# A change to a kernel

A Trainium2 kernel in raw Bass. Each change is traced through the code before it is run; then its result is given, and at the end why.

## The inputs

From the reference program:

~~~python
kernel_name = 'mk_gnn_ffn_d1_gnn_r8_e6a30b'
~~~

The reference program's inputs, by name, type and shape:

~~~text
x: float32 [6250, 256]
src: int32 [200000]
dst: int32 [200000]
L0_gnn_W: float32 [256, 256]
L0_gnn_b: float32 [256]
L0_ffn_W_gat: float32 [256, 16]
L0_ffn_att_src: float32 [4, 4]
L0_ffn_att_dst: float32 [4, 4]
L0_ffn_b_gat: float32 [16]
L0_ffn_ln_gamma: float32 [16]
L0_ffn_ln_beta: float32 [16]
L0_ffn_W1: float32 [4, 256, 512]
L0_ffn_b1: float32 [4, 512]
L0_ffn_W2: float32 [4, 512, 256]
L0_ffn_b2: float32 [4, 256]
L0_ffn_edge_index: int32 [2, 131072]
~~~

## The kernel

This version passes the check below. Parts that the changes do not touch are left out, as marked.

~~~python
import concourse.bass as bass
from concourse import mybir
from concourse.alu_op_type import AluOpType as ALU
from contextlib import ExitStack
F32 = mybir.dt.float32
BF16 = mybir.dt.bfloat16
I32 = mybir.dt.int32
ACT = mybir.ActivationFunctionType
AX = mybir.AxisListType
P = 128
KEY_BIAS = 0x10000000
FIELD = 0x1FFF
# ... lines 13 to 56 left out
PLANS = {"first": sort_plan(FIRST_W, True), "second": sort_plan(SECOND_W, True), "route": sort_plan(ROUTE_W, False)}
WIDTHS = {"first": FIRST_W, "second": SECOND_W, "route": ROUTE_W}
TURNS = {net: [s for s in PLANS[net][0] if s[0] == "turn"] for net in PLANS}
def gnn_ffn_kernel(nc, x, src, dst, gnn_W, gnn_b, W_gat, att_src, att_dst, b_gat, ln_gamma, ln_beta,
# ... lines 61 to 64 left out
    EXP, _, HID = W1.shape
    HEADS = att_src.shape[0]
    FEAT = HEADS * EXP
    ROW = FEAT + 2 * HEADS
    DX = D + ROW
    WX = DX + ROW
    NX = DX + 6
    KC = D // P
    FC = HID // P
    NB = -(-N // P)
    NBP = NB + 1
    TAIL = N - (NB - 1) * P
    CHUNKS = 2
    RAW_W = (500, 1101)
    MORE = 64
    C_E = (P * RAW_W[0], P * 1024 + MORE * (RAW_W[1] - 1024))
    C_COUNTED = (C_E[0], P * RAW_W[1])
    C_W = (FIRST_W, SECOND_W)
    assert sum(C_E) == E1
    WIN = 2
# ... lines 85 to 90 left out
    C_WINS = [-(-e // G) for e in C_E]
    C_STEPS = [w + NB - 1 for w in C_WINS]
    WIN_FROM, STEP_FROM = (0, C_WINS[0]), (0, C_STEPS[0])
    WINS, STEPS = sum(C_WINS), sum(C_STEPS)
    halves = lambda n: [(0, n)] if n <= 300 else [(0, n // 2), (n // 2, n)]
    STEP_PARTS = [halves(n) for n in C_STEPS]
# ... lines 97 to 101 left out
    HQ = 10
    DIGITS_FROM, DIGITS_END = 64, 24
    ROUTE_MARKS = 98
    MARKS = NB
    GG = EXP - 1
    CHT = 4
    NCH = NB // CHT
    REST = NB - NCH * CHT
    GW = -(-(E2 + P * MARKS) // (P * GG * NCH))
    HCOLS = E2_W
    TG = (E2 + P * MARKS) // P
    LAST_W = TG - GW * (GG * NCH - 1)
# ... lines 114 to 119 stand in the diff
    ctx = ExitStack()
    with ctx:
        dram = lambda n, s, d=F32: nc.dram_tensor(n, s, d, kind="Internal").ap()
        brow_d = dram("brow_d", (3, WX), BF16)
        keys2_d = dram("keys2_d", (P * ROUTE_W,), I32)
        h_d = dram("h_d", (NBP * P, DX))
        xT_d = dram("xT_d", (P, NBP, KC * P))
        tab_d = dram("tab_d", (P * NBP, ROW))
        y_d = dram("y_d", (NB * P, EXP, D))
        sums_d = dram("sums_d", (P * TG, ROW))
        def sb(name, shape, dt=F32):
            return ctx.enter_context(nc.sbuf_tensor(name, shape, dt))
        def sem(name):
            return ctx.enter_context(nc.semaphore(name))
        BLOCKS = {net: -(-WIDTHS[net] // P) for net in WIDTHS}
        T_W = {net: BLOCKS[net] * P for net in WIDTHS}
        SORT_AREA = max(2 * T_W["route"] + 2 * E2_W + FIRST_W * 2 + 2 * RAW_W[1] + C_STEPS[1] + 2 * HCOLS + STEPS, 11460)
        big = sb("big", [P, NBP * NX + SORT_AREA])
        nodes = big[:, 0:NBP * NX]
        nodes3 = nodes.rearrange("p (n c) -> p n c", c=NX)
        node_stats = nodes3[:, :, DX:NX]
        o = NBP * NX
# ... lines 142 to 148 left out
        edge_rows = big[:, raw_at:raw_at + 2 * FIRST_W + 2 * RAW_W[1]]
        ROWS_AT = (0, 2 * FIRST_W)
        rows_raw, cols_raw = [], []
        for c in range(CHUNKS):
            rows_raw.append(big[:, o:o + RAW_W[c]].bitcast(I32))
            cols_raw.append(big[:, o + (FIRST_W, RAW_W[1])[c]:o + (FIRST_W, RAW_W[1])[c] + RAW_W[c]].bitcast(I32))
            o += 2 * (FIRST_W, RAW_W[1])[c]
        tile_rows = [edge_rows[:, ROWS_AT[c]:ROWS_AT[c] + C_W[c]] for c in range(CHUNKS)]
        tile_cols = [edge_rows[:, ROWS_AT[c] + (FIRST_W, RAW_W[1])[c]:ROWS_AT[c] + (FIRST_W, RAW_W[1])[c] + C_W[c]].bitcast(I32)
                     for c in range(CHUNKS)]
        block_over = big[:, o:o + C_STEPS[1]]
        o += C_STEPS[1]
# ... lines 161 to 164 left out
        assert o <= NBP * NX + SORT_AREA
        area = [NBP * NX]
        def over(*shape):
            size = 1
            for d in shape:
# ... lines 170 to 172 left out
            if len(shape) == 1:
                return columns
            if len(shape) == 2:
                return columns.rearrange("p (a b) -> p a b", a=shape[0])
            return columns.rearrange("p (a b c) -> p a b c", a=shape[0], b=shape[1])
        edge_ring = over(GG, GW, ROW)
        head_row = over(ROW)
        gat_slot = over(GG, GW).bitcast(I32)
        b_first, b_in, b_reset = over(GW), over(GW), over(GW)
        e_blk = over(GW, HEADS)
        m_run = over(GW + 1, HEADS)
        expo = over(GW, 2 * HEADS)
        keep = over(GW, HEADS)
# ... lines 186 to 193 left out
        nsum = over(NB, ROW)
# ... lines 195 to 199 left out
        assert area[0] <= NBP * NX + SORT_AREA
        gathered = sb("gathered", [P, RING, WIN, DX])
        flat = gathered[:, :, :, :].rearrange("p r t c -> p (r t c)")
# ... lines 203 to 211 stand in the diff
        wraw = flat[:, 8 * D + 4 * DX:10 * D + 4 * DX].rearrange("p (k c) -> p k c", k=KC)
        wt = flat[:, 10 * D + 4 * DX:10 * D + 4 * DX + KC * WX].rearrange("p (k c) -> p k c", k=KC)
# ... lines 214 to 217 left out
        ident = sb("ident", [P, P])
        iota_c = sb("iota_c", [P, P])
# ... lines 220 to 222 left out
        bits = sb("bits", [P, 1], I32)
        sign = sb("sign", [P, 1])
# ... lines 225 to 232 stand in the diff
        ring_tab = late[32:33, 0:STEPS].bitcast(I32)
        node_tab = late[64:65, 0:STEPS].bitcast(I32)
# ... lines 235 to 237 left out
        assert 2 * STEPS + LAY_MAX <= CHT * KC * P + NBP * ROW
        xc = late[:, 0:CHT * KC * P].rearrange("p (n c) -> p n c", n=CHT)
        table = late[:, CHT * KC * P:].rearrange("p (n f) -> p n f", f=ROW)
# ... lines 241 to 247 left out
        IDX_W = GW * GG * NCH
        flags = sb("flags", [P, IDX_W + 2 * (TG + 1)])
        edge_idx = flags[:, 0:IDX_W].bitcast(I32)
# ... lines 251 to 256 stand in the diff
        brow = mid[0:1, 1216:1216 + 2 * WX].rearrange("p (a c) -> p a c", a=2)
        brow_parts = late[0:1, 0:3 * WX // 2].bitcast(BF16).rearrange("p (a c) -> p a c", a=3)
# ... lines 259 to 261 left out
        wg = sb("wg", [P, KC, ROW])
# ... lines 263 to 270 left out
        tails_t = step_iota[0:NS, 0:4 * P].rearrange("p (a c) -> p a c", a=4)
# ... lines 272 to 275 left out
        SPILL_PARTS = [(a, min(a + BANK_NODES, NB), at) for a, at in zip(range(0, NB, BANK_NODES), (6, 7, 0))]
        head_node = sb("head_node", [P, 2])
        head_i = sb("head_i", [P, 3], I32)
        ps = ctx.enter_context(nc.psum_tensor("ps", [P, 8 * 512], F32))
        bank = lambda b: ps[:, b * 512:(b + 1) * 512]
        h_banks = [ps[:, b * 512:(b + 2) * 512].rearrange("p (t c) -> p t c", t=2) for b in (2, 6)]
        ps_step = [bank(2 + j)[:, 0:DX] for j in range(PRING)]
# ... lines 283 to 288 stand in the diff
                S[name] = sem(name)
            return S[name]
        raw_in, w_in, w2_in = [s("raw_in0"), s("raw_in1")], s("w_in"), s("w2_in")
# ... lines 292 to 313 left out
        xn2_ready, xn2_turned, xT2_ready = s("xn2_ready"), s("xn2_turned"), s("xT2_ready")
        xT_stored = [s("xT_stored0"), s("xT_stored1")]
        wg_ready, wg_summed = s("wg_ready"), s("wg_summed")
# ... lines 317 to 322 stand in the diff
        head_in, block_steps, block_expo, block_exp, block_summed = (
            s("head_in"), s("block_steps"), s("block_expo"), s("block_exp"), s("block_summed"))
        block_stored = [s(f"block_stored{g}") for g in range(GG)]
# ... lines 326 to 353 left out
        UNITS = NBP // 2
# ... lines 355 to 368 left out
        stat_tiles = lambda gap: range(min(STAT_FIRST + STAT_TILES * gap, NBP), min(STAT_FIRST + STAT_TILES * (gap + 1), NBP))
        NORM_PARTS = X_PARTS
        VAR_GAP = {-(-(NORM_PARTS[m + 1] - STAT_FIRST) // STAT_TILES): m for m in (1, 2)}
        COST = {"low": 1.37, "high": 1.35, "flip": 0.5, "lay": 1.2, "tiles": 5.0, "keys": 4.0, "save": 0.3, "flags": 9.0}
        def place(entries, first, last):
            total = sum(COST.get(entry[0], 0.7) for _, entry in entries)
            where, at, spent = [], first, 0.0
            for net, entry in entries:
                at = max(at, first + int((last - first - 8) * spent / total))
# ... lines 378 to 401 left out
        for at, net, entry in SIDE:
# ... lines 403 to 412 left out
        def upper_halves(net, which):
# ... lines 414 to 416 left out
            rest = max(width - whole - d, 0)
# ... lines 418 to 433 left out
        def _(sp):
# ... lines 435 to 445 left out
            for q, a in enumerate((att_src, att_dst)):
                sp.dma_start(att[:, q, :], a.rearrange("(o h) e -> o (h e)", o=1).to_broadcast([P, FEAT])).then_inc(wg_in, 16)
# ... lines 448 to 451 left out
            for raw, edges in ((rows_raw[1], src), (cols_raw[1], dst)):
                split = C_E[0] + P * 1024
                sp.dma_start(raw[:, 0:1024], edges[C_E[0]:split].rearrange("(p t) -> p t", p=P)).then_inc(raw_in[1], 16)
                sp.dma_start(raw[0:MORE, 1024:RAW_W[1]], edges[split:E1].rearrange("(p t) -> p t", p=MORE)).then_inc(raw_in[1], 16)
# ... lines 456 to 458 left out
            for q, a in enumerate((b_gat, ln_gamma, ln_beta)):
                sp.dma_start(gpar[:, q, :], a.rearrange("(o f) -> o f", o=1).to_broadcast([P, FEAT])).then_inc(w2_in, 16)
# ... lines 461 to 478 left out
            def note_window(i, j):
                sp.wait_ge(rows_in[j], 32 * i + 32)
                sp.sem_inc(landed, 1)
            def free_window(w):
                steps = sp.value_load(free_tab[0:1, bass.ds(w, 1)], min_val=1, max_val=STEPS)
                sp.wait_ge(step_done, steps)
                sp.sem_inc(slot_free, 1)
# ... lines 486 to 509 left out
            sp.dma_start(tab_d.rearrange("(p n) f -> p n f", p=P), table[:, :, :]).then_inc(table_stored, 16)
            def store_xT(u, par):
                sp.wait_ge(xT2_ready, u + 1)
                sp.dma_start(xT_d[:, bass.ds(2 * u, 2), :], xT[:, par, :].rearrange("p (t c) -> p t c", t=2)).then_inc(xT_stored[par], 16)
# ... lines 514 to 519 left out
            def load_chunk(start, tiles):
                sp.dma_start(xc[:, 0:tiles, :], xT_d[:, bass.ds(start, tiles), :]).then_inc(xc_in, 16)
            def expert_outputs(i, start, tiles, next_start, blocks):
                for e in range(EXP):
                    if e == EXP - 1 and next_start is not None:
                        sp.wait_ge(up_done, (i + 1) * EXP * FC)
                        load_chunk(next_start, CHT)
                    sp.wait_ge(y_copied, EXP * i + e + 1)
                    sp.dma_start(y_d[bass.ds(start * P, tiles * P), e, :].rearrange("(n p) c -> p n c", p=P),
                                 yst[:, e % 2, 0:tiles, :]).then_inc(y_stored[e % 2], 16)
                    if blocks and e < GG:
                        k = (i - 1) * GG + e
                        width = LAST_W if next_start is None and e == GG - 1 else GW
                        sp.wait_ge(block_summed, k + 1)
                        sp.dma_start(sums_d.rearrange("(p t) f -> p t f", p=P)[:, bass.ds(k * GW, width), :],
                                     edge_ring[:, e, 0:width, :]).then_inc(block_stored[e], 16)
            load_chunk(NCH * CHT, REST)
            expert_outputs(0, NCH * CHT, REST, 0, False)
            with sp.Fori(1, NCH) as i:
                expert_outputs(i, (i - 1) * CHT, CHT, i * CHT, True)
            expert_outputs(NCH, (NCH - 1) * CHT, CHT, None, True)
            for e in range(2):
                sp.wait_ge(y_stored[e], 16 * (NCH + 1) * EXP // 2)
            def load_final(q, j):
                sp.dma_start(fin_slot[j].rearrange("p t e c -> p t (e c)"),
                             y_d[bass.ds(q * 2 * P, 2 * P), :, :].rearrange("(t p) e c -> p t (e c)", p=P)).then_inc(fin_in[j], 16)
# ... lines 546 to 560 left out
        def _(pool):
            nc.gpsimd.memset(nodes[:, (NB - 1) * NX:NBP * NX], 0.0).then_inc(consts, 1)
            nc.gpsimd.memset(ident[:, :], 0.0).then_inc(consts, 1)
            nc.gpsimd.memset(tri[:, :], 1.0).then_inc(consts, 1)
            pool.wait_ge(consts, 3)
            nc.gpsimd.affine_select(out=ident[:, :], in_=ident[:, :], compare_op=ALU.not_equal, fill=1.0, base=0,
                                    pattern=[[-1, P]], channel_multiplier=1).then_inc(consts, 1)
            nc.gpsimd.affine_select(out=tri[:, :], in_=tri[:, :], compare_op=ALU.is_ge, fill=0.0, base=0,
                                    pattern=[[1, P]], channel_multiplier=-1).then_inc(consts, 1)
            nc.gpsimd.memset(ones[:, :], 1.0).then_inc(consts, 1)
            nc.gpsimd.memset(zero_bf[:, :], 0.0).then_inc(consts, 1)
            nc.gpsimd.iota(iota_i[:, :], [[0, 1]], base=0, channel_multiplier=1).then_inc(consts, 1)
            nc.gpsimd.iota(iota_c[:, :], [[1, P]], base=0, channel_multiplier=0,
# ... lines 574 to 580 stand in the diff
                           allow_small_or_imprecise_dtypes=True).then_inc(consts, 1)
            nc.gpsimd.memset(ones_bf[:, :], 1.0).then_inc(consts, 1)
            def normalise(u):
# ... lines 584 to 606 left out
            for c in range(CHUNKS):
                pool.wait_ge(tiles_ready, c + 1)
                for w in range(C_WINS[c]):
# ... lines 610 to 612 left out
                    for t in range(WIN):
                        at = WIN * w + t
                        nc.gpsimd.indirect_dma_start(
                            gathered[:, n % RING, t, :], None, h_d[:, :],
                            bass.IndirectOffsetOnAxis(ap=tile_cols[c][:, at:at + 1], axis=0)).then_inc(rows_in[n % RING], 16)
            pool.wait_ge(table_stored, 16)
            pool.wait_ge(slot_ready, 1)
            nc.gpsimd.indirect_dma_start(
                head_row, None, tab_d[:, :], bass.IndirectOffsetOnAxis(ap=head_i[:, 0:1], axis=0)).then_inc(head_in, 16)
            def gather_block(i, g, width, first):
                pool.wait_ge(slot_ready, GG * i + g + 2)
                if not first:
                    pool.wait_ge(block_stored[g], 16 * i)
                pool.sem_inc(gathers_begun, 1)
                for q in range(width):
                    nc.gpsimd.indirect_dma_start(
# ... lines 629 to 640 stand in the diff
            for m in range(2):
                for n in range(NODE_PARTS[m], NODE_PARTS[m + 1]):
                    nc.gpsimd.indirect_dma_start(
                        nsum[:, n, :], None, sums_d[:, :],
                        bass.IndirectOffsetOnAxis(ap=end_idx[:, n:n + 1], axis=0)).then_inc(node_sums_in[m], 16)
        @block.scalar
        def _(act):
            turns_done = [0]
            def turn_copies(net, cur, way):
# ... lines 650 to 652 left out
                if net == "first":
                    nc.scalar.activation(to[:, 0:256], bank(0)[:, 0:256], ACT.Copy).then_inc(turn_copied, 1)
                    return
                nc.scalar.activation(to[:, 0:512], bank(0), ACT.Copy)
                act.wait_ge(turned, 2 * turns_done[0])
                nc.scalar.activation(to[:, 512:1024], bank(1), ACT.Copy)
                left = WIDTHS[net] - 1024
                if way == "F":
                    nc.scalar.activation(to[:, 1024:1024 + left], bank(7)[:, 0:left], ACT.Copy).then_inc(turn_copied, 1)
                else:
                    nc.scalar.activation(to[0:left, 1024:1152], bank(7)[0:left, 0:P], ACT.Copy).then_inc(turn_copied, 1)
            steps_seen = [0]
            def shade(net, turned_before, which):
# ... lines 666 to 670 left out
                for to, frm in upper_halves(net, which):
                    last = nc.scalar.activation(to, frm, ACT.Copy)
                last.then_inc(shaded, 1)
            def count_signs(q):
                c, b = divmod(q, NBP)
                if q == 0 or q == NBP:
# ... lines 677 to 680 left out
                nc.scalar.activation(junk[:, 0:RAW_W[c]], rows_raw[c], ACT.Sign, bias=thr[:, b:b + 1],
# ... lines 682 to 686 left out
            def copy_xT(u):
# ... lines 688 to 690 left out
                nc.scalar.activation(xT[:, u % 2, :], bank(4 + u % 2), ACT.Copy).then_inc(xT_ready, 1)
            def copy_h(u):
# ... lines 693 to 697 left out
                nc.scalar.activation(hst[:, par, :, :], h_banks[par][:, :, 0:DX], ACT.Copy).then_inc(h_copied, 1)
# ... lines 699 to 709 left out
            nc.scalar.activation(wt[:, :, DX:WX], wg[:, :, :], ACT.Copy).then_inc(wt_copied, 1)
# ... lines 711 to 736 left out
            def rows_of_step(k):
# ... lines 738 to 741 left out
                if starts_load(k):
                    n = load_count(k)
                    rows_at[:] = nc.values_load_multi_w_load_instructions(
                        row_tab[0:1, k:k + n], engines=(mybir.EngineType.Activation,), min_val=0, max_val=ROWS_AT[1] + C_W[1] - WIN,
                        skip_runtime_bounds_check_because="the table holds clamped columns")[1]
                nc.scalar.activation(step_rows[:, k % ROWS_RING, :], edge_rows[:, bass.ds(rows_at[k - load_start(k)], WIN)], ACT.Copy).then_inc(rows_ready, 1)
            def digit(q):
                if q >= HQ:
                    act.wait_ge(digit_done, q + 1 - HQ)
                nc.scalar.activation(oh_hi[:, q % HQ, :], digit_axis[:, 0:64], ACT.Sign, bias=dig_hi[:, q:q + 1])
                nc.scalar.activation(oh_lo[:, q % HQ, :], digit_axis[:, :], ACT.Sign, bias=dig_lo[:, q:q + 1]).then_inc(digit_ready, 1)
# ... lines 753 to 758 left out
            for k in range(STEPS):
# ... lines 760 to 770 left out
                if RING <= k < RING + NBP:
                    count_signs(NBP + k - RING)
            act.wait_ge(var_ready, 1)
            nc.scalar.activation(std[:, :], mv[:, :, 1], ACT.Sqrt).then_inc(std_ready, 1)
            def copy_xT2(u, par, first):
# ... lines 776 to 778 left out
                nc.scalar.activation(xT[:, par, :], bank(4 + par), ACT.Copy).then_inc(xT2_ready, 1)
            for par in range(2):
                copy_xT2(par, par, True)
            with act.Fori(1, UNITS // 2) as i:
# ... lines 783 to 789 stand in the diff
                        if not (first and e < 2):
# ... lines 791 to 796 stand in the diff
                    nc.scalar.activation(yst[:, e % 2, 0:tiles, :].rearrange("p n c -> p (n c)"),
                                         ps[:, 1024:1024 + tiles * D], ACT.Copy).then_inc(y_copied, 1)
                    if blocks and e < GG:
# ... lines 800 to 807 stand in the diff
                part = slice(NODE_PARTS[m], NODE_PARTS[m + 1])
                act.wait_ge(share_expo, m + 1)
                nc.scalar.activation(shares[:, :, part, :], shares[:, :, part, :], ACT.Exp).then_inc(share_exp, 1)
# ... lines 811 to 815 left out
                for k in (range(EARLY_TILES), range(EARLY_TILES, len(PE_TILES)))[m]:
                    if k >= DIAGS:
                        act.wait_ge(fin_mul, k - DIAGS + 1)
                    for e in range(EXP):
                        last = nc.scalar.activation(diags[:, k % DIAGS, e, :], ident[:, :], ACT.Copy, scale=gate[:, e, PE_TILES[k]:PE_TILES[k] + 1])
                    last.then_inc(diag_ready, 1)
        @block.tensor
        def _(pe):
            pe.wait_ge(consts, 4)
            pe.wait_ge(w_in, 48)
            for k in range(KC):
                for m in range(KC):
                    last = nc.tensor.transpose(bank(7)[:, (k * KC + m) * P:(k * KC + m + 1) * P],
                                               wraw[:, m, k * P:(k + 1) * P], ident[:, :])
# ... lines 830 to 832 left out
            for m in range(KC):
                last = nc.tensor.matmul(bank(6)[:, 0:ROW], ones[:, :], wg[:, m, :], start=(m == 0), stop=(m == KC - 1))
            last.then_inc(wg_summed, 1)
            pe.wait_ge(wg_ready, 2)
            for k in range(KC):
                for m in range(KC):
                    nc.tensor.matmul(bank(6)[:, k * ROW:(k + 1) * ROW], wraw[:, m, k * P:(k + 1) * P], wg[:, m, :],
                                     start=(m == 0), stop=(m == KC - 1))
            for m in range(KC):
                last = nc.tensor.matmul(bank(6)[0:1, KC * ROW:(KC + 1) * ROW], bcol[:, m:m + 1], wg[:, m, :], start=(m == 0), stop=(m == KC - 1))
            last.then_inc(wt_turned, 1)
            pe.wait_ge(wt_copied, 1)
            def turn_x(u, par, ready, turned_x, first, until):
# ... lines 846 to 848 left out
                for t in range(2 * KC):
                    last = nc.tensor.transpose(bank(4 + par)[:, t * P:(t + 1) * P], xn[:, par, t * P:(t + 1) * P], ident[:, :])
                last.then_inc(turned_x, 1)
            def multiply_h(u, par, first):
# ... lines 853 to 855 left out
                for t in range(2):
                    o = h_banks[par][:, t, 0:WX]
                    for k in range(KC):
                        at = (t * KC + k) * P
# ... lines 860 to 863 left out
            def turn(net, cur, way, lay=None):
# ... lines 865 to 869 left out
                width, blocks = WIDTHS[net], BLOCKS[net]
                order = [0, 1, 2, 3] if net == "first" else [0, 1, 2, 3, 8, 4, 5, 6, 7]
                first = 2 if net == "first" else 4
                for n, b in enumerate(order):
# ... lines 874 to 876 left out
                    rows = min(P, width - b * P)
# ... lines 878 to 883 left out
            def lay_steps(c, n):
# ... lines 885 to 892 left out
                if stage == 0:
                    pe.wait_ge(sums_ready, (c + 1) * NBP)
                    nc.tensor.matmul(tab[0:NB, 0:1], signsum[:, c, 0:NB], ones[:, 0:1], start=True, stop=True)
                    nc.tensor.matmul(tab[0:NB, 1:2], signsum[:, c, 1:NBP], ones[:, 0:1], start=True, stop=True).then_inc(count_done, 1)
# ... lines 897 to 919 left out
            def step(k):
# ... lines 921 to 928 left out
                for t in range(WIN):
                    last = nc.tensor.matmul(ps_step[k % PRING], onehot[:, k % RING, t, :], flat[:, bass.ds(slot + t * DX, DX)],
                                            start=(t == 0), stop=(t == WIN - 1))
                last.then_inc(step_done, 1)
            def digit(q):
                pe.wait_ge(digit_ready, q + 1)
                nc.tensor.matmul(ps_hist, oh_lo[:, q % HQ, :], oh_hi[:, q % HQ, :], start=False, stop=False).then_inc(digit_done, 1)
# ... lines 936 to 949 left out
            turn_x(1, 1, xn2_ready, xn2_turned, True, None)
            with pe.Fori(1, UNITS // 2) as i:
# ... lines 952 to 958 stand in the diff
                    for f in range(FC):
                        if not (first and e == 0 and f < 2):
                            pe.wait_ge(act_done, (i * EXP + e) * FC + f - 1)
                        for k in range(KC):
# ... lines 963 to 968 stand in the diff
                    for n in range(tiles):
                        y = ps[:, 1024 + n * D:1024 + (n + 1) * D]
                        for f in range(FC):
# ... lines 972 to 980 stand in the diff
            last.then_inc(tails_turned, 1)
            pe.wait_ge(runs_ready, 1)
            nc.tensor.transpose(bank(5)[:, 0:NS], run_s[:, 0:P], ident[0:NS, 0:NS])
            nc.tensor.transpose(bank(5)[:, NS:2 * NS], run_m[:, 0:P], ident[0:NS, 0:NS]).then_inc(runs_turned, 1)
            pe.wait_ge(spill_ready, 1)
            for a, b, at in SPILL_PARTS:
                last = nc.tensor.matmul(bank(at)[:, 0:(b - a) * NC], spill_lo, spill_hi[:, a:b, :].rearrange("p n f -> p (n f)"),
# ... lines 988 to 990 left out
            for k, n in enumerate(PE_TILES):
# ... lines 992 to 996 left out
                for e in range(EXP):
                    last = nc.tensor.matmul(bank(k % HELD)[:, 0:D], diags[:, k % DIAGS, e, :], fin_slot[q % FR][:, t, e, :],
# ... lines 999 to 1001 left out
        def _(dve):
            V = nc.vector
            n = [0]
            def done(ins):
                n[0] += 1
                ins.then_inc(vec, 1)
                dve.wait_ge(vec, n[0])
            turns_done, shades = [0], [0]
            def shaded_step(net, which):
# ... lines 1011 to 1015 left out
                for hi, thi in upper_halves(net, (kind, 1 - cur, d)):
                    at = frm[:, 0:T_W[net] if kind == "low" else width // (2 * d) * 2 * d]
                    if len(thi.shape) == 3:
                        whole = at.shape[1]
                        lo = at.rearrange("p (b s d) -> p b s d", s=2, d=d)[:, :, 0, :]
                        tlo = to[:, 0:whole].rearrange("p (b s d) -> p b s d", s=2, d=d)[:, :, 0, :]
                    else:
                        whole = at.shape[1]
                        lo, tlo = frm[:, whole:whole + thi.shape[1]], to[:, whole:whole + thi.shape[1]]
# ... lines 1025 to 1076 left out
            def turn_begin():
                dve.sem_inc(sort_ready, 1)
# ... lines 1079 to 1085 left out
            def layer_stats():
                dve.wait_ge(stats_in, C_STEPS[1] + 1)
# ... lines 1088 to 1091 left out
                dve.sem_inc(var_ready, 1)
# ... lines 1093 to 1098 left out
            V.memset(rows_raw[1][MORE:P, 1024:RAW_W[1]], 0x3FFF).then_inc(consts, 1)
# ... lines 1100 to 1118 left out
            def chunk_tiles(c):
                net = ("first", "second")[c]
                at = PLANS[net][1]
# ... lines 1122 to 1127 left out
                dve.sem_inc(tiles_ready, 1)
            def lay_steps(c, n):
# ... lines 1130 to 1137 left out
                if stage == 0:
# ... lines 1139 to 1148 left out
                    dve.sem_inc(steps_ready, 1)
                    done(V.tensor_scalar(split_all[0:NB, :], ones[0:NB, :], small[0:NB, 5:6], None, ALU.mult))
                elif stage == 1:
                    done(V.tensor_copy(small[0:NB, 4:5], tab[0:NB, 2:3]))
                    done(V.tensor_scalar(block_over[0:NB, 0:C_STEPS[c]], step_iota[0:NB, 0:C_STEPS[c]], small[0:NB, 4:5], None, ALU.is_ge))
                    dve.sem_inc(steps_ready, 1)
                elif stage == 2:
                    V.tensor_scalar(block_base[:, k], tab[:, 0:b - a], float(P), None, ALU.mult)
                    done(V.tensor_scalar(node_tab[:, k], tab[64:65, 0:b - a], float(NX), None, ALU.mult))
                    dve.sem_inc(steps_ready, 1)
                elif stage == 3:
# ... lines 1160 to 1170 left out
                    dve.sem_inc(steps_ready, 1)
                else:
# ... lines 1173 to 1178 left out
                    dve.sem_inc(steps_ready, 1)
                    if b == C_WINS[c]:
                        dve.sem_inc(tab_ready, 1)
# ... lines 1182 to 1224 left out
            for at, which in enumerate(FIRST_STEPS):
                if at == 16:
                    dve.wait_ge(x_in[0], 16)
                    done(tile_stats(range(STAT_FIRST)))
                    for b in range(STAT_FIRST):
                        last = V.bn_aggr(mv[:, b, :], stats[:, b, :])
                    done(last)
                    variances(0)
                if at == 20:
                    attention_weights()
                if at == 23:
                    centre_weights()
                if at == 24:
# ... lines 1238 to 1251 left out
            V.tensor_scalar(last_row[:, :], ones[:, :], ident[:, P - 1:P], None, ALU.mult)
            V.tensor_scalar_add(digit_axis[:, :], iota_c[:, :], 0.5).then_inc(digits_in, 1)
# ... lines 1254 to 1265 left out
            def route_flags():
# ... lines 1267 to 1271 left out
                V.tensor_copy(head_node[:, :], head_i[:, 1:3])
                V.tensor_scalar_min(head_i[:, 0:1], head_i[:, 0:1], N - 1)
                done(V.tensor_scalar_min(edge_idx[:, 0:TG], edge_idx[:, 0:TG], N - 1))
# ... lines 1275 to 1280 stand in the diff
                V.tensor_copy(inside[:, :], key2)
                done(V.tensor_scalar(starts[:, :], key2, -1.0, 1.0, ALU.mult, ALU.add))
            def spread(k):
# ... lines 1284 to 1286 left out
                V.scalar_tensor_tensor(out=onehot[:, k % RING, :, :], in0=ps_iota.unsqueeze(1).to_broadcast([P, WIN, P]),
                                       scalar=block_base[:, k:k + 1],
                                       in1=step_rows[:, k % ROWS_RING, :].unsqueeze(2).to_broadcast([P, WIN, P]),
                                       op0=ALU.add, op1=ALU.is_equal).then_inc(onehot_ready, 1)
            nodes_at, last_col = [None], [None]
            def block_stats(k):
                dve.wait_ge(step_added, k + 1)
                V.bn_stats(nodes[:, bass.ds(last_col[0] + DX, 6)], nodes[:, bass.ds(last_col[0], D)]).then_inc(stats_in, 1)
            def add_step(k):
# ... lines 1296 to 1298 left out
                if starts_load(k):
                    n = load_count(k)
                    nodes_at[:] = nc.values_load_multi_w_load_instructions(
                        node_tab[0:1, k:k + n], engines=(mybir.EngineType.DVE,), min_val=0, max_val=NB * NX,
                        skip_runtime_bounds_check_because="a step's block is one of the NBP blocks")[1]
# ... lines 1304 to 1306 left out
                V.tensor_tensor(nodes[:, bass.ds(col, DX)], nodes[:, bass.ds(col, DX)], ps_step[k % PRING], ALU.add).then_inc(step_added, 1)
                last_col[0] = col
            def over_features(a):
                return a.unsqueeze(2).to_broadcast([P, NBP, ROW])
            own = nodes3[:, :, D:DX]
            dve.wait_ge(h_copied, UNITS)
            done(V.tensor_copy(ps_iota, iota_c[:, :]))
            V.bn_stats(node_stats[:, NB, :], nodes3[:, NB, 0:D]).then_inc(stats_in, 1)
            done(V.tensor_tensor(own, own, over_features(std[:, :]), ALU.mult))
            for k in range(STEPS):
                for net, entry in DVE_AT[k]:
# ... lines 1318 to 1324 left out
                    elif kind == "tiles":
                        chunk_tiles(1)
                    elif kind == "keys":
# ... lines 1328 to 1332 left out
                        dve.sem_inc(sort_stepped, 1)
                    elif kind == "save":
                        dve.sem_inc(keys2_ready, 1)
                    elif kind == "flags":
                        route_flags()
                    elif kind == "flip":
                        sort_step(net, entry)
                        dve.sem_inc(sort_stepped, 1)
                    else:
                        shaded_step(net, entry)
                        if FOLLOWED[net, id(entry)]:
                            dve.sem_inc(sort_stepped, 1)
# ... lines 1345 to 1356 left out
            V.tensor_tensor(table[:, :, :], own, over_features(rstd[:, :]), ALU.mult).then_inc(table_ready, 1)
            dve.sem_inc(slot_ready, 1)
            for g in range(GG):
                V.tensor_copy(gat_slot[:, g, :], edge_idx[:, g * GW:(g + 1) * GW]).then_inc(slot_ready, 1)
# ... lines 1361 to 1366 left out
            def normalise(u, par, first):
                if not first:
                    dve.wait_ge(xn2_turned, u - 1)
                for t in range(2):
                    last = V.tensor_scalar(xn[:, par, t * D:(t + 1) * D], nodes[:, bass.ds((2 * u + t) * NX, D)],
                                           mv[:, bass.ds(2 * u + t, 1), 0:1].rearrange("p a b -> p (a b)"),
                                           rstd[:, bass.ds(2 * u + t, 1)], ALU.subtract, ALU.mult)
# ... lines 1374 to 1376 left out
            with dve.Fori(1, UNITS // 2) as i:
# ... lines 1378 to 1386 left out
            V.tensor_reduce(small[:, 0:1], starts[:, 0:TG], axis=AX.X, op=ALU.max)
            done(V.tensor_reduce(small[:, 1:2], starts[:, 1:TG + 1], axis=AX.X, op=ALU.max))
# ... lines 1389 to 1393 left out
            V.tensor_scalar(spill_lo, iota_c[:, :], head_node[:, 1:2], None, ALU.is_equal)
# ... lines 1395 to 1400 left out
            V.memset(run_s[:, 0:1], 0.0)
            dve.wait_ge(head_in, 16)
            done(V.tensor_copy(carry_dst, head_row[:, FEAT + HEADS:ROW]))
# ... lines 1404 to 1410 stand in the diff
                scores, exps, kept = e_blk[:, 0:width, :], expo[:, 0:width, :], keep[:, 0:width, :]
                waits = [0]
                def after(ins):
                    waits[0] += 1
# ... lines 1415 to 1421 stand in the diff
                V.tensor_scalar(reset, starts[:, bass.ds(k * GW, width)], NEG, None, ALU.mult)
                after(V.tensor_copy(going, inside[:, bass.ds(k * GW, width)]))
                after(V.tensor_tensor(rows[:, :, FEAT + HEADS:ROW], rows[:, :, FEAT + HEADS:ROW], over_heads(first), ALU.mult))
                for h in range(HEADS):
                    last = V.tensor_tensor_scan(scores[:, :, h], going, rows[:, :, FEAT + HEADS + h], carry_dst[:, h:h + 1], ALU.mult, ALU.add)
                after(last)
                after(V.tensor_copy(carry_dst, scores[:, width - 1, :]))
                after(V.tensor_tensor(scores, scores, rows[:, :, FEAT:FEAT + HEADS], ALU.add))
                after(V.scalar_tensor_tensor(out=scores, in0=scores, scalar=0.2, in1=scores, op0=ALU.mult, op1=ALU.max))
                for h in range(HEADS):
                    last = V.tensor_tensor_scan(m_run[:, 1:width + 1, h], reset, scores[:, :, h], m_run[:, 0, h:h + 1], ALU.add, ALU.max)
                after(last)
                V.tensor_tensor(exps[:, :, 0:HEADS], scores, m_run[:, 1:width + 1, :], ALU.subtract)
                V.tensor_tensor(exps[:, :, HEADS:2 * HEADS], m_run[:, 0:width, :], m_run[:, 1:width + 1, :], ALU.subtract).then_inc(block_expo, 1)
                dve.wait_ge(block_exp, k + 1)
                V.tensor_copy(rows[:, :, NS:ROW], m_run[:, 1:width + 1, :])
                V.tensor_copy(m_run[:, 0, :], m_run[:, width, :])
                for h in range(HEADS):
                    V.tensor_tensor(rows[:, :, h * EXP:(h + 1) * EXP], rows[:, :, h * EXP:(h + 1) * EXP],
                                    exps[:, :, h].unsqueeze(2).to_broadcast([P, width, EXP]), ALU.mult)
                V.tensor_copy(rows[:, :, FEAT:NS], exps[:, :, 0:HEADS])
                after(V.scalar_tensor_tensor(out=kept, in0=exps[:, :, HEADS:2 * HEADS], scalar=1.0, in1=over_heads(going),
                                             op0=ALU.min, op1=ALU.mult))
                for f in range(NS):
                    head = f // EXP if f < FEAT else f - FEAT
                    last = V.tensor_tensor_scan(rows[:, :, f], kept[:, :, head], rows[:, :, f], carry_sum[:, f:f + 1], ALU.mult, ALU.add)
# ... lines 1448 to 1459 stand in the diff
                V.tensor_copy(tails[:, 1, h * EXP:(h + 1) * EXP], m_run[:, 0, h:h + 1].to_broadcast([P, EXP]))
            V.tensor_copy(tails[:, 1, FEAT:NS], m_run[:, 0, :]).then_inc(tails_ready, 1)
            dve.wait_ge(tails_turned, 1)
            done(V.tensor_copy(tails_t[:, :, :].rearrange("p a c -> p (a c)"), bank(4)[0:NS, :]))
# ... lines 1464 to 1471 left out
            V.tensor_scalar(row_vals[:, 0:NS], bank(5)[:, 0:NS], small[:, 4:5], None, ALU.mult)
            V.tensor_scalar(row_vals[:, NS:NS + HEADS], bank(5)[:, NS + FEAT:2 * NS], small[:, 4:5], None, ALU.mult)
            done(V.tensor_copy(row_vals[:, NS + HEADS:NC], small[:, 4:5]))
            V.scalar_tensor_tensor(out=spill_hi, in0=iota_c[:, 0:NB].unsqueeze(2).to_broadcast([P, NB, NC]), scalar=head_node[:, 0:1],
                                   in1=row_vals.unsqueeze(1).to_broadcast([P, NB, NC]),
                                   op0=ALU.is_equal, op1=ALU.mult).then_inc(spill_ready, 1)
            dve.wait_ge(spill_done, 1)
            for a, b, at in SPILL_PARTS:
                last = V.tensor_copy(carried[:, a:b, :].rearrange("p n f -> p (n f)"), bank(at)[:, 0:(b - a) * NC])
            done(last)
            done(V.tensor_scalar(den[:, :, 0], carried[:, :, NC - 1], -1.0, -NEG, ALU.add, ALU.mult))
            done(V.tensor_tensor(m_carried, carried[:, :, NS:NS + HEADS], den[:, :, 0].unsqueeze(2).to_broadcast([P, NB, HEADS]), ALU.add))
            def gates(m):
# ... lines 1485 to 1490 left out
                points, places, pick = score[:, :, part], rank[:, :, part], chosen[:, :, part]
# ... lines 1492 to 1494 left out
                over_n = lambda a: a.unsqueeze(1).to_broadcast([P, count, FEAT])
                over_f = lambda a: a.unsqueeze(2).to_broadcast([P, count, FEAT])
                over_e = lambda a: a.unsqueeze(2).to_broadcast([P, count, EXP])
                dve.wait_ge(node_sums_in[m], 16 * count)
                done(V.tensor_tensor(maxima, sums[:, :, NS:ROW], over_max, ALU.max))
                V.tensor_tensor(share[:, 0, :, :], sums[:, :, NS:ROW], maxima, ALU.subtract)
# ... lines 1501 to 1554 left out
            def add_product(k):
                x1 = nodes3[:, PE_TILES[k], 0:D]
                dve.wait_ge(fin_mul, k + 1)
                V.tensor_tensor(x1, x1, bank(k % HELD)[:, 0:D], ALU.add).then_inc(fin_step, 1)
# ... lines 1559 to 1561 left out
            dve.sem_inc(gates_ready, 1)
# ... lines 1563 to 1565 left out
            dve.sem_inc(gates_ready, 1)
# ... lines 1567 to 1587 left out
def kernel(**inputs):
# ... lines 1589 to 1598 left out
    shape = inputs["x"].shape
# ... lines 1600 to 1603 left out
~~~

## The check

Each version is built for the chip and then run in the instruction-level simulator with its race detector on. The run must end, and the outputs must be finite and agree with the reference within bounds. A version can fail by a data race, a semaphore race, a deadlock, NaN or inf, wrong values, a read of memory that it has not written, or a refusal by the build. The simulator fills memory that was never written with NaN and refuses most reads of bytes that still belong to an earlier tile.

## Change 1, to the kernel above

~~~diff
--- before.py
+++ after.py
@@ -114,6 +114,8 @@
     block_width = lambda i, g: LAST_W if i == NCH - 1 and g == GG - 1 else GW
     assert (E2 + P * MARKS) % P == 0 and 0 < LAST_W <= GW
     BLOCK_WAITS = 9
+    PICKS = 4
+    PREPS = GG * NCH - 2
     NODE_PARTS = (0, 16, NB)
     NS = FEAT + HEADS
     NC = NS + HEADS + 1
@@ -203,9 +205,16 @@
         hidden = flat[:, 0:2 * FC * CHT * P].rearrange("p (s f c) -> p s f c", s=2, f=FC)
         mid = sb("mid", [P, RING * WIN * P])
         onehot = mid[:, :].rearrange("p (r t c) -> p r t c", r=RING, t=WIN)
-        junk = sb("junk", [P, RAW_W[1]], BF16)
+        scratch = sb("scratch", [P, 64 * HQ // 2 + P * HQ // 2 + (RAW_W[1] + 1) // 2])
+        oh_hi = scratch[:, 0:64 * HQ // 2].bitcast(BF16).rearrange("p (q c) -> p q c", q=HQ)
+        oh_lo = scratch[:, 64 * HQ // 2:(64 + P) * HQ // 2].bitcast(BF16).rearrange("p (q c) -> p q c", q=HQ)
+        junk = scratch[:, (64 + P) * HQ // 2:].bitcast(BF16)[:, 0:RAW_W[1]]
+        products = scratch[:, 0:NBP * ROW].rearrange("p (n f) -> p n f", f=ROW)
+        picked_rows = scratch[:, NBP * ROW:NBP * ROW + PICKS * ROW].rearrange("p (m f) -> p m f", f=ROW)
         yst = mid[:, :].rearrange("p (s n c) -> p s n c", s=2, n=CHT)
-        step_iota = sb("step_iota", [P, C_STEPS[1]])
+        step_iota = sb("step_iota", [P, max(C_STEPS[1], 2 * PICKS * P, 4 * P)])
+        low_hot = step_iota[:, 0:PICKS * P].rearrange("p (m c) -> p m c", m=PICKS)
+        low_hot_t = step_iota[:, PICKS * P:2 * PICKS * P].rearrange("p (m c) -> p m c", m=PICKS)
         xn = flat[:, 0:4 * D].rearrange("p (u c) -> p u c", u=2)
         xT = flat[:, 4 * D:8 * D].rearrange("p (u c) -> p u c", u=2)
         hst = flat[:, 8 * D:8 * D + 4 * DX].rearrange("p (u t c) -> p u t c", u=2, t=2)
@@ -225,8 +234,6 @@
         thr = sb("thr", [P, NBP])
         signsum = sb("signsum", [P, CHUNKS, NBP])
         zero_bf = sb("zero_bf", [P, P], BF16)
-        oh_hi = sb("oh_hi", [P, HQ, 64], BF16)
-        oh_lo = sb("oh_lo", [P, HQ, P], BF16)
         digit_axis = sb("digit_axis", [P, P])
         late = sb("late", [P, CHT * KC * P + NBP * ROW])
         wait_tab = late[0:1, 0:STEPS].bitcast(I32)
@@ -251,6 +258,11 @@
         starts = flags[:, IDX_W:IDX_W + TG + 1]
         inside = flags[:, IDX_W + TG + 1:IDX_W + 2 * (TG + 1)]
         stats = sb("stats", [P, NBP, 6])
+        pick_at = stats[:, :, :].rearrange("p n s -> p (n s)")
+        LISTED = GG * NCH - 1
+        low_of = pick_at[:, 0:LISTED * PICKS]
+        high_of = pick_at[:, LISTED * PICKS:2 * LISTED * PICKS]
+        listed = lambda a: a[:, 0:LISTED * GW].rearrange("p (b q) -> p b q", q=GW)[:, :, GW - PICKS:GW]
         mv = sb("mv", [P, NBP, 2])
         std = sb("std", [P, NBP])
         rstd = sb("rstd", [P, NBP])
@@ -283,6 +295,7 @@
         ps_hist = bank(6)[:, 0:64]
         ps_iota = bank(5)[:, 0:P]
         ps_tab = [bank(1), bank(7)]
+        ps_pick = ps[:, 4 * 512:4 * 512 + NBP * ROW]
         S = {}
         def s(name):
             if name not in S:
@@ -317,6 +330,8 @@
         table_ready, table_stored, ends_ready = s("table_ready"), s("table_stored"), s("ends_ready")
         slot_ready, gathers_begun = s("slot_ready"), s("gathers_begun")
         gat_in = [s(f"gat_in{g}") for g in range(GG)]
+        low_ready, low_turned, low_copied = s("low_ready"), s("low_turned"), s("low_copied")
+        rows_picked, rows_masked, rows_chosen = s("rows_picked"), s("rows_masked"), s("rows_chosen")
         xc_in, up_done, act_done, down_done, y_copied = (s("xc_in"), s("up_done"), s("act_done"),
                                                          s("down_done"), s("y_copied"))
         y_stored = [s("y_stored0"), s("y_stored1")]
@@ -574,7 +589,7 @@
                            allow_small_or_imprecise_dtypes=True).then_inc(consts, 1)
             nc.gpsimd.iota(thr[:, :], [[-P, NBP]], base=0, channel_multiplier=0,
                            allow_small_or_imprecise_dtypes=True).then_inc(consts, 1)
-            nc.gpsimd.iota(step_iota[:, :], [[1, C_STEPS[1]]], base=0, channel_multiplier=0,
+            nc.gpsimd.iota(step_iota[:, 0:C_STEPS[1]], [[1, C_STEPS[1]]], base=0, channel_multiplier=0,
                            allow_small_or_imprecise_dtypes=True).then_inc(consts, 1)
             nc.gpsimd.iota(mark_iota[:, :], [[1, ROUTE_MARKS]], base=0, channel_multiplier=ROUTE_MARKS).then_inc(consts, 1)
             nc.gpsimd.iota(node_iota[:, :], [[P, 64]], base=0, channel_multiplier=1,
@@ -629,12 +644,12 @@
                         edge_ring[:, g, q, :], None, tab_d[:, :],
                         bass.IndirectOffsetOnAxis(ap=gat_slot[:, g, q:q + 1], axis=0)).then_inc(gat_in[g], 16)
             for g in range(GG):
-                gather_block(0, g, GW, True)
+                gather_block(0, g, GW - PICKS if g else GW, True)
             with pool.Fori(1, NCH - 1) as i:
                 for g in range(GG):
-                    gather_block(i, g, GW, False)
+                    gather_block(i, g, GW - PICKS, False)
             for g in range(GG):
-                gather_block(NCH - 1, g, block_width(NCH - 1, g), False)
+                gather_block(NCH - 1, g, GW - PICKS if g < GG - 1 else LAST_W, False)
             for g in range(GG):
                 pool.wait_ge(block_stored[g], 16 * NCH)
             pool.wait_ge(ends_ready, 1)
@@ -783,7 +798,7 @@
                 for par in range(2):
                     copy_xT2(2 * i + par, par, False)
             copy_xT2(UNITS - 1, 0, False)
-            def expert_chunk(i, tiles, first, blocks):
+            def expert_chunk(i, tiles, first, blocks, picks=()):
                 for e in range(EXP):
                     for f in range(FC):
                         act.wait_ge(up_done, (i * EXP + e) * FC + f + 1)
@@ -791,6 +806,10 @@
                             act.wait_ge(down_done, i * EXP + e - 1)
                         nc.scalar.activation(hidden[:, e % 2, f, 0:tiles * P], bank(f % 2)[:, 0:tiles * P], ACT.Gelu,
                                              bias=b1s[:, e, f:f + 1]).then_inc(act_done, 1)
+                    if e in picks:
+                        act.wait_ge(low_turned, (i - 1) * GG + e + 1)
+                        nc.scalar.activation(low_hot_t, bank(7)[:, 0:PICKS * P].rearrange("p (m c) -> p m c", m=PICKS),
+                                             ACT.Copy).then_inc(low_copied, 1)
                     act.wait_ge(down_done, i * EXP + e + 1)
                     if not (first and e < 2):
                         act.wait_ge(y_stored[e % 2], 16 * (2 * i + e // 2))
@@ -800,8 +819,9 @@
                         act.wait_ge(block_expo, (i - 1) * GG + e + 1)
                         nc.scalar.activation(expo, expo, ACT.Exp).then_inc(block_exp, 1)
             expert_chunk(0, REST, True, False)
-            with act.Fori(1, NCH + 1) as i:
-                expert_chunk(i, CHT, False, True)
+            with act.Fori(1, NCH) as i:
+                expert_chunk(i, CHT, False, True, range(GG))
+            expert_chunk(NCH, CHT, False, True, range(1))
             act.wait_ge(run_expo, 1)
             nc.scalar.activation(run_e[:, :, :], run_e[:, :, :], ACT.Exp).then_inc(run_exp, 1)
             for m in range(2):
@@ -952,7 +972,14 @@
                 for par in range(2):
                     turn_x(2 * i + par, par, xn2_ready, xn2_turned, False, xT2_ready)
             turn_x(UNITS - 1, 0, xn2_ready, xn2_turned, False, xT2_ready)
-            def expert_chunk(i, tiles, first):
+            def pick(j, m):
+                pe.wait_ge(rows_chosen, j * PICKS + m + 1)
+                flat_table = table.rearrange("p n f -> p (n f)")
+                for a in range(0, NBP * ROW, 512):
+                    b = min(a + 512, NBP * ROW)
+                    last = nc.tensor.matmul(ps_pick[:, a:b], low_hot_t[:, m, :], flat_table[:, a:b], start=True, stop=True)
+                last.then_inc(rows_picked, 1)
+            def expert_chunk(i, tiles, first, picks=(), rest=()):
                 T = tiles * P
                 pe.wait_ge(xc_in, 16 * i + 16)
                 for e in range(EXP):
@@ -963,6 +990,15 @@
                             last = nc.tensor.matmul(bank(f % 2)[:, 0:T], w1s[:, e, k, f * P:(f + 1) * P],
                                                     xc[:, 0:tiles, k * P:(k + 1) * P], start=(k == 0), stop=(k == KC - 1))
                         last.then_inc(up_done, 1)
+                    j = (i - 1) * GG + e
+                    if e in rest:
+                        for m in range(1, PICKS):
+                            pick(j - 1, m)
+                    if e in picks:
+                        pe.wait_ge(low_ready, j + 1)
+                        for m in range(PICKS):
+                            last = nc.tensor.transpose(bank(7)[:, m * P:(m + 1) * P], low_hot[:, m, :], ident[:, :])
+                        last.then_inc(low_turned, 1)
                     pe.wait_ge(act_done, (i * EXP + e + 1) * FC)
                     if not (first and e == 0):
                         pe.wait_ge(y_copied, i * EXP + e)
@@ -972,9 +1008,14 @@
                             nc.tensor.matmul(y, hidden[:, e % 2, f, n * P:(n + 1) * P], w2s[:, e, f, :], start=(f == 0), stop=False)
                         last = nc.tensor.matmul(y, ones[0:1, :], b2s[0:1, e, :], start=False, stop=True)
                     last.then_inc(down_done, 1)
+                    if e in picks:
+                        pe.wait_ge(low_copied, j + 1)
+                        pick(j, 0)
             expert_chunk(0, REST, True)
-            with pe.Fori(1, NCH + 1) as i:
-                expert_chunk(i, CHT, False)
+            expert_chunk(1, CHT, False, range(GG), range(1, GG))
+            with pe.Fori(2, NCH) as i:
+                expert_chunk(i, CHT, False, range(GG), range(GG))
+            expert_chunk(NCH, CHT, False, range(1), range(2))
             pe.wait_ge(tails_ready, 1)
             for q in range(4):
                 last = nc.tensor.transpose(bank(4)[0:NS, q * P:(q + 1) * P], tails[:, q, :], ident[:, :])
@@ -1275,6 +1316,9 @@
                 for at, low in ((head_i[:, 0:1], head_i[:, 1:2]), (edge_idx[:, 0:TG], starts[:, 0:TG].bitcast(I32))):
                     done(V.tensor_scalar(low, at, P - 1, None, ALU.bitwise_and))
                     done(V.tensor_scalar(at, at, LOW_BITS, None, ALU.logical_shift_right))
+                    if low.shape[1] > 1:
+                        for where, index in ((low_of, low), (high_of, at)):
+                            done(V.tensor_copy(where.rearrange("p (b m) -> p b m", m=PICKS), listed(index)))
                     done(V.scalar_tensor_tensor(out=at, in0=low, scalar=float(NBP), in1=at, op0=ALU.mult, op1=ALU.add))
                 V.memset(edge_idx[:, TG:], 0)
                 done(V.tensor_scalar(key2, key2, 13, 1, ALU.logical_shift_right, ALU.bitwise_and))
@@ -1404,7 +1448,7 @@
             for e in range(EXP - 1):
                 last = V.memset(upper[:, e, e + 1:], 1.0)
             done(last)
-            def router_block(i, g, more, width=GW):
+            def router_block(i, g, more, width=GW, picked=True, prepares=True):
                 k = i * GG + g
                 over_heads = lambda a: a.unsqueeze(2).to_broadcast([P, width, HEADS])
                 first, reset, going = b_first[:, 0:width], b_reset[:, 0:width], b_in[:, 0:width]
@@ -1415,7 +1459,14 @@
                     ins.then_inc(block_steps, 1)
                     dve.wait_ge(block_steps, k * BLOCK_WAITS + waits[0])
                 rows = edge_ring[:, g, 0:width, :]
-                dve.wait_ge(gat_in[g], i * (16 * GW) + 16 * width)
+                if prepares:
+                    for m in range(PICKS):
+                        last = V.tensor_scalar(low_hot[:, m, :], iota_c[:, :], low_of[:, bass.ds((k + 1) * PICKS + m, 1)], None, ALU.is_equal)
+                    last.then_inc(low_ready, 1)
+                dve.wait_ge(gat_in[g], i * (16 * (GW - PICKS)) + 16 * (width - PICKS if picked and g else width))
+                if picked:
+                    dve.wait_ge(rows_chosen, k * PICKS + 1)
+                    V.tensor_copy(rows[:, GW - PICKS:GW, :], picked_rows)
                 if more:
                     V.tensor_copy(gat_slot[:, g, :], edge_idx[:, bass.ds((k + GG) * GW, GW)]).then_inc(slot_ready, 1)
                 V.tensor_copy(first, starts[:, bass.ds(k * GW, width)])
@@ -1448,12 +1499,26 @@
                 after(last)
                 V.tensor_copy(carry_sum, rows[:, width - 1, 0:NS]).then_inc(block_summed, 1)
                 assert waits[0] == BLOCK_WAITS
+                if prepares:
+                    for m in range(PICKS):
+                        at = k * PICKS + m
+                        dve.wait_ge(rows_picked, at + 1)
+                        dve.wait_ge(rows_chosen, at + 1)
+                        V.scalar_tensor_tensor(out=products, in0=iota_c[:, 0:NBP].unsqueeze(2).to_broadcast([P, NBP, ROW]),
+                                               scalar=high_of[:, bass.ds((k + 1) * PICKS + m, 1)],
+                                               in1=ps_pick.rearrange("p (n f) -> p n f", f=ROW),
+                                               op0=ALU.is_equal, op1=ALU.mult).then_inc(rows_masked, 1)
+                        dve.wait_ge(rows_masked, at + 1)
+                        V.tensor_reduce(picked_rows[:, m, :], products.rearrange("p n f -> p f n"), axis=AX.X, op=ALU.add).then_inc(rows_chosen, 1)
             dve.wait_ge(table_stored, 16)
-            with dve.Fori(0, NCH - 1) as i:
+            dve.sem_inc(rows_chosen, 1)
+            for g in range(GG):
+                router_block(0, g, True, GW, g > 0)
+            with dve.Fori(1, NCH - 1) as i:
                 for g in range(GG):
                     router_block(i, g, True)
             for g in range(GG):
-                router_block(NCH - 1, g, False, block_width(NCH - 1, g))
+                router_block(NCH - 1, g, False, block_width(NCH - 1, g), g < GG - 1, g == 0)
             dve.wait_ge(block_summed, GG * NCH)
             V.tensor_copy(tails[:, 0, :], carry_sum)
             for h in range(HEADS):
~~~

### Trace

1. Inventory, in diff order.
 - Constants `PICKS = 4`, `PREPS`.
 - `scratch` replaces `junk`, `oh_hi`, `oh_lo`, and also holds `products` and `picked_rows`. `step_iota` is widened for `low_hot` and `low_hot_t`; its iota is restricted to `C_STEPS[1]` columns.
 - `low_of`/`high_of` lie over `stats`. `ps_pick` starts at bank 4.
 - Six semaphores are added.
 - Pool gathers four fewer columns in every block except the first and last.
 - ACT copies bank 7 to `low_hot_t`. PE gains transposes and `pick`, with its loop peeled.
 - `route_flags` fills the lists. `router_block` builds one-hots, copies `picked_rows`, and prepares the next block. The DVE loop is peeled.

2. Sizes. `16 * (2 * i + e // 2)` and `16 * (NCH + 1) * EXP // 2` fit EXP = 4, so GG = 3. Three spill parts with HEADS = 4 give ROW = 24, NC = 25 and NB above 40. `scratch` is 320+640+551 = 1511 words. The BF16 tail is 1102 elements for 1101. `products` plus `picked_rows` is (NBP+4)*24, which fits up to NBP = 58. N itself is in omitted lines. Within that bound `ps_pick` is under 1536 columns, so it stays in banks 4 to 6 and leaves bank 7 to the transposes. Lists need 2*4*(3*NCH-1) = 24*NCH-8 words of 6*NBP; 4*NCH <= NB makes this fit. `scratch` costs about what it replaces and `step_iota` grows modestly; the full total cannot be formed.

3. Do the lists hold the right node? `low` is index & 127, and `at` is shifted before `done(V.tensor_copy(where..., listed(index)))`, then turned into low*NBP+high. The lists are taken between, so they hold low and high themselves, converted to fp32. `tab_d` is `(p n)` and `table[p, n]` matches. `listed` takes columns GW-4..GW-1 of blocks 0..LISTED-1, inside TG = LISTED*GW + LAST_W. The clamp to N-1 precedes it.

4. Is the product right? `low_hot[p, m, c]` is 1 where c is edge p's low. Transposed as lhsT, the matmul yields table row low_p for all n. The mask keeps n = high_p, and the sum over n gives ROW values in `picked_rows[:, m, :]`. Each output piece is at most 512 columns from a bank start with `start=True`. The STT has one PSUM tensor input, which is legal; the Trainium skill's PSUM page permits one. PE, ACT and DVE are all allowed to touch PSUM.

5. Could 0 times a bad table entry make NaN? The phantom tile is zeroed by the memset of `nodes[:, (NB - 1) * NX:NBP * NX]` and gets its own `bn_stats`, so finite entries are expected; the epsilon lines are omitted. No printed line makes one infinite.

6. Gather counts. Slot 0: round 0 brings 16*GW, later rounds 16*(GW-4). The wait `i*16*(GW-4) + 16*width` with g = 0 is exactly the total. Slot 1 at round i: (i+1)*16*(GW-4), equal. Slot 2 in the last round: i*16*(GW-4)+16*LAST_W with `picked` false, equal. Each threshold is the full total, so no partial DMA satisfies it.

7. Preparation counts. Block k prepares k+1 for k = 0..3*NCH-3 (`g == 0` in the last round). PE picks: chunk 1 e = 0..2 gives j = 0..2; the loop 2..NCH-1 continues; chunk NCH has `range(1)`, j = 3*NCH-3. `rest` in chunk 1 finishes j = 0, 1; each later chunk at e = 0 finishes the preceding j; the last chunk's e = 0, 1 finish the final two. ACT has the same set. Every pick has one consumer.

8. Does rows_chosen gate correctly? It starts at 1 from `dve.sem_inc`. pick(0,0) needs 1, pick(0,1) needs 2, after the first reduce. Block 1 needs 5, after four reduces. pick(j,m) cannot overwrite `ps_pick` before the previous mask finished, since the reduce waits on `rows_masked`. `products` is rewritten only after `rows_chosen >= at+1`, and reduced only after `rows_masked`.

9. One-hot buffers. `low_hot` for k+1 is written after `rows_picked` of block k, which follows the transposes on PE, where matmuls complete in order per the Trainium skill's TensorE page. ACT rewrites `low_hot_t` after `low_turned` of j+1, issued after picks (j,1..3). PE rewrites bank 7 only after `low_copied` of j. Earlier users of bank 7 on DVE precede `low_ready`; ACT readers of banks 4 and 5 precede `low_copied`.

10. Could PE, ACT and DVE lock? Chunk 1, e = 1: PE issues its up matmuls, then waits in pick(0,1) for DVE block 0. Block 0 needs `block_exp` 1, which ACT did after e = 0's y copy. PE waits `low_ready` 2, written by DVE at the start of block 1, before its gather wait. ACT holds at `low_turned` 2 after its gelus, which depend only on ups and downs already issued ahead of the picks. Then pick(1,0) follows the down matmuls. In a middle chunk at e = 0, the rest of block 3i-4 needs an exp done at the prior e = 2. In the last chunk e = 1 finishes the final picks and e = 2, 3 add none. SP's reload waits `up_done` of e = 3, with no pick ahead of it. No cycle.

11. New write `V.tensor_copy(rows[:, GW - PICKS:GW, :], picked_rows)` against the previous store from that slot: Pool waits `block_stored[g] >= 16*i` before the gathers, and DVE waits for those gathers, so the store is finished. Its first consumer follows the `after` wait on the later `going` copy, a completed instruction on a strict-FIFO engine. The wait closes the read-after-write hazard of which the VectorE page warns.

12. Aliases. `scratch`'s digit and sign users are earlier on ACT and PE, ordered through `low_copied` and `rows_picked`. `table` must survive after its store: the printed load writes only `xc`, columns below CHT*KC*P. Omitted views of `late` are not decidable. `stats` feeds the early variances on the same DVE queue; its omitted later uses are likewise unseen. `tails_t` is written after all picks.

13. No fault follows from the printed lines. The riskiest access is PE reading `table` and refilling `ps_pick` beside DVE; `pe.wait_ge(rows_chosen, j * PICKS + m + 1)` closes it. The remaining doubt is omitted aliases and space. The forecast is a pass.

Verdict before the run: it passes the check (chance of passing: 80 in 100).

### Result

The version passed the check. It also gave the right result on a Trainium2 chip.

## Why change 1 passed

A near version failed with a semaphore race:

~~~text
SemaphoreRace: DVE (I-80593) waits for semaphore $172 gat_in0 >= 832, which can be met by Pool (I-6779) (incremented it to 496), Pool (I-6782) (incremented it to 512), Pool (I-6785) (incremented it to 528), Pool (I-6788) (incremented it to 544), Pool (I-6791) (incremented it to 560), Pool (I-6794) (incremented it to 576), Pool (I-6797) (incremented it to 592), Pool (I-6800) (incremented it to 608), Pool (I-6803) (incremented it to 624), Pool (I-6806) (incremented it to 640), Pool (I-6809) (incremented it to 656), Pool (I-6812) (incremented it to 672), Pool (I-6815) (incremented it to 688), Pool (I-6818) (incremented it to 704), Pool (I-6821) (incremented it to 720), Pool (I-6824) (incremente [cut]
~~~

From that version to this one:

~~~diff
--- before.py
+++ after.py
@@ -1464,5 +1464,5 @@
                         last = V.tensor_scalar(low_hot[:, m, :], iota_c[:, :], low_of[:, bass.ds((k + 1) * PICKS + m, 1)], None, ALU.is_equal)
                     last.then_inc(low_ready, 1)
-                dve.wait_ge(gat_in[g], i * (16 * (GW - PICKS)) + 16 * (width - PICKS if picked else width))
+                dve.wait_ge(gat_in[g], i * (16 * (GW - PICKS)) + 16 * (width - PICKS if picked and g else width))
                 if picked:
                     dve.wait_ge(rows_chosen, k * PICKS + 1)
~~~

The easiest place to break is the count on `gat_in[g]`. Slot 0 alone takes a full block first (`GW - PICKS if g else GW`) and `GW - PICKS` columns in each later round.

The message fixes the size. 832 = 2 * 16 * 26 gives GW = 30, and the first increment named, 496, is 480 + 16. At i = 1 slot 0 therefore runs from 480 to 480 + 416 = 896.

The near version waited for 416 + 16 * 26 = 832, that is 64 too low. Any 22 of the round's 26 gathers could meet it while four were still landing, which is why the message lists many Pool increments.

`if picked and g else width` makes the wait 416 + 480 = 896, the full total. Slots 1 and 2 begin with 26 columns, so `width - PICKS` is exact for them, and the last block, with `picked` false, asks for its whole `LAST_W`.

The deciding rule comes from the message: no varying subset of increments may meet a wait. The DMA page agrees that intermediate values do not show which bytes have landed. Pool cannot run ahead into the slot, because it waits on `block_stored[g]`. On the pick side, `rows_chosen` and `rows_masked` gate each reuse of `ps_pick` and `products`.

The trace in hindsight. The forecast was right. Step 6 decided it: it counted slot 0 as "16*GW, later rounds 16*(GW-4)" and matched the wait to the total, which is 896 at i = 1, where the near version asked for 832. One clause is false as written: step 10 says that SP's wait on `up_done` of e = 3 has "no pick ahead of it", but in PE's order the picks of e = 0 to 2, `pick(j, 0)` at e = 2 among them, come before those up matmuls. The conclusion stands, because that pick waits only for DVE's previous block and not for SP's reload. Step 2 left the space total and N open; steps 5 and 12 left the epsilon and the omitted views of `late` and `stats` undecided. The pass settles that the build fits and that those views do no harm in this run; the chip's right result agrees. Step 13 named PE reading `table` and refilling `ps_pick` as the riskiest access, while the near run broke at the gather wait.

To carry over. When a change removes some gathers from every round but the first of one slot, recompute the cumulative semaphore total per slot and round, and check that each wait equals that total and not a value that part of the round can reach.
